# A change to a kernel

A Trainium2 kernel in raw Bass. Each change is traced through the code before it is run; then its result is given, and at the end why.

## The inputs

From the reference program:

~~~python
kernel_name = 'mk_adj_resnorm_d1_adj_r2_044b35'
_drawn_inputs = setup_inputs
def setup_inputs(seed: int=0):
    np.random.seed(seed)
    _w = jnp.asarray
    def _rec_inputs():
        import jax
        import jax.numpy as jnp
        _gk = jax.random.key(seed)
        x = -0.0005207 + 1.001 * jax.random.normal(jax.random.fold_in(_gk, 1), (4096, 128), jnp.float32)
        _a = jax.random.bernoulli(jax.random.fold_in(_gk, 2), 0.00390625, (4096, 4096))
        adj = _a.astype(jnp.int32)
        return (x, adj)
    x, adj = _rec_inputs()
    def _L0_gnn_setup():
        import jax, jax.numpy as jnp
        import numpy as np
        N = 4096
        IN_F = 128
        OUT_F = 128
        ALPHA = 0.2
        NEG_INF = -1000000000000.0
        def _xavier(key, shape, gain=1.414):
            fan_in, fan_out = (shape[0], shape[1])
            bound = gain * np.sqrt(6.0 / (fan_in + fan_out))
            return jax.random.uniform(key, shape, jnp.float32, -bound, bound)
        key = jax.random.key(seed)
        k1, k2, k3, k4 = jax.random.split(key, 4)
        inp = jax.random.normal(k1, (N, IN_F), jnp.float32)
        adj = jax.random.randint(k2, (N, N), 0, 2, jnp.int32)
        W = _xavier(k3, (IN_F, OUT_F))
        a = _xavier(k4, (2 * OUT_F, 1))
        return {'inp': inp, 'adj': adj, 'W': W, 'a': a}
    _L0_gnn_all = _L0_gnn_setup()
    _L0_gnn_in = {k: v for k, v in _L0_gnn_all.items() if k in ('W', 'a')}
    del _L0_gnn_all
    return {'x': x, 'adj': adj, 'L0_gnn_W': _L0_gnn_in['W'], 'L0_gnn_a': _L0_gnn_in['a']}
def setup_inputs(seed=0):
    import zlib
    import numpy as np
    out = dict(_drawn_inputs(seed))
    spreads = {}
    factors = {}
    for name, (base, spread) in spreads.items():
        noise = np.random.default_rng([zlib.crc32(name.encode()), seed]).standard_normal(out[name].shape)
        drawn = base * np.exp(spread * noise) if base else spread * noise
        out[name] = jnp.asarray(drawn.astype(out[name].dtype))
    for name, factor in factors.items():
        out[name] = (out[name] * factor).astype(out[name].dtype)
    return out
~~~

## The kernel

This version passes the check below. Lines that stand in the diff are not repeated here, as marked.

~~~python
from contextlib import ExitStack
import numpy as np
import concourse.bass as bass
from concourse import mybir
F32 = mybir.dt.float32
BF16 = mybir.dt.bfloat16
I32 = mybir.dt.int32
ALU = mybir.AluOpType
ACT = mybir.ActivationFunctionType
AX = mybir.AxisListType
P = 128
N = 4096
TILES = 8
ROWS = TILES * P
HALF = ROWS // 2
CHUNKS = N // ROWS
STEPS = N // P
PAIR = 2
UNITS = STEPS // PAIR
ADJ_RING = 4
BODY = ADJ_RING
TURNS = UNITS // BODY
MASK_RING = BODY
P_RING = PAIR * BODY
GROUP = 2
# ... lines 26 to 35 stand in the diff
BANK = 512
SLOT = 256
# ... lines 38 to 45 stand in the diff
            return ctx.enter_context(nc.sbuf_tensor(name, shape, dt))
        def sem(name):
            return ctx.enter_context(nc.semaphore(name))
        xT = sb("xT", [P, N])
# ... lines 50 to 58 stand in the diff
        x_pair = sb("x_pair", [P, 2])
        x_sum = sb("x_sum", [P, 1])
# ... lines 61 to 76 stand in the diff
        adj_ring = sb("adj_ring", [P, ADJ_RING, PAIR, ROWS], I32)
        mask_ring = sb("mask_ring", [P, MASK_RING, PAIR, ROWS], BF16)
        p_ring = sb("p_ring", [P, P_RING, ROWS])
        x_sb = sb("x_sb", [P, 2, ROWS])
        empty = sb("empty", [P, TILES])
        total = sb("total", [P, TILES])
        scale = sb("scale", [P, TILES])
        num = sb("num", [P, ROWS])
        h_new = sb("h_new", [P, ROWS])
        exp_h = sb("exp_h", [P, ROWS])
        part_sum = sb("part_sum", [P, ROWS])
        resid = sb("resid", [P, ROWS])
# ... lines 89 to 95 stand in the diff
        res = sb("res", [P, 2, ROWS])
        ps = ctx.enter_context(nc.psum_tensor("ps", [P, 8 * BANK], F32))
        def acc(chunk):
# ... lines 99 to 134 stand in the diff
        r_rows_ready = sem("r_rows_ready")
        r_stored = sem("r_stored")
        r_landed = sem("r_landed")
        r_raw = sem("r_raw")
        r_ready = sem("r_ready")
        hsum_summed = sem("hsum_summed")
        hsum_copied = sem("hsum_copied")
# ... lines 142 to 153 stand in the diff
        total_done = sem("total_done")
        scale_ready = sem("scale_ready")
        num_ready = sem("num_ready")
        h_new_ready = sem("h_new_ready")
        exp_ready = sem("exp_ready")
        part_ready = sem("part_ready")
        resid_ready = sem("resid_ready")
        stats_ready = sem("stats_ready")
        moments_ready = sem("moments_ready")
        var_ready = sem("var_ready")
        rstd_ready = sem("rstd_ready")
        res_ready = sem("res_ready")
        last_res_ready = sem("last_res_ready")
# ... lines 167 to 176 stand in the diff
                    sp.wait_ge(mask_ready, turn * BODY + (s - ADJ_RING + 1))
                    sp.dma_start(adj_ring[:, s], adj[bass.ds(turn * BODY + s, 1)].rearrange("u p k i -> p (u k) i")
                                 ).then_inc(adj_landed[s], 16)
            for g in range(GROUPS):
                cols = slice(g * GROUP * P, (g + 1) * GROUP * P)
                sp.wait_ge(last_res_ready, g + 1)
                sp.dma_start(out[CHUNKS - 1][:, cols], res[:, (CHUNKS - 1) % 2, cols]).then_inc(last_stored, 16)
            sp.wait_ge(last_stored, 16 * GROUPS)
        @block.gpsimd
        def _(pool):
            pool.wait_ge(xsum_done, CHUNKS)
            nc.gpsimd.tensor_tensor(x_pair[:], x_part[:, 0:2], x_part[:, 2:4], ALU.add).then_inc(xsum_added, 1)
            pool.wait_ge(xsum_added, 1)
            nc.gpsimd.tensor_tensor(x_sum[:], x_pair[:, 0:1], x_pair[:, 1:2], ALU.add).then_inc(xsum_added, 1)
            pool.wait_ge(xsum_added, 2)
            pool.wait_ge(consts_set, 1)
            nc.gpsimd.tensor_scalar(x_sum_wide[:], ones_sq[:], x_sum[:], None, ALU.mult).then_inc(xsum_spread, 1)
            def make_y(tiles):
                nc.gpsimd.tensor_tensor(y3[:, tiles, 0:P], y3[:, tiles, 0:P],
                                        f[:, tiles].unsqueeze(2).broadcast_to([P, tiles.stop - tiles.start, P]), ALU.mult
# ... lines 197 to 216 stand in the diff
                return tensor[:, tiles[0] * P:(tiles[-1] + 1) * P]
            def new_h(g, before, tiles):
                t = slice(tiles[0], tiles[-1] + 1)
                pool.wait_ge(scale_ready, g + 1)
                pool.wait_ge(num_ready, g + 1)
                if before:
                    pool.wait_ge(resid_ready, before)
                nc.gpsimd.tensor_tensor(rows_of(h_new, tiles).rearrange("p (n c) -> p n c", c=P),
                                        rows_of(num, tiles).rearrange("p (n c) -> p n c", c=P),
                                        scale[:, t].unsqueeze(2).broadcast_to([P, len(tiles), P]), ALU.mult
                                        ).then_inc(h_new_ready, 1)
            def inverse_deviation(g, before, tiles):
                t = slice(tiles[0], tiles[-1] + 1)
                pool.wait_ge(moments_ready, g + 1)
                nc.gpsimd.tensor_scalar(var_eps[:, t], moments[:, t, 1], EPS, None, ALU.add).then_inc(var_ready, 1)
                pool.wait_ge(var_ready, g + 1)
                if before:
                    pool.wait_ge(res_ready, before)
                nc.gpsimd.tensor_tensor(rstd[:, t], var_eps[:, t], power[:, t], ALU.pow).then_inc(rstd_ready, 1)
            for c in range(CHUNKS - 1):
                new_h(c, c, range(TILES))
                pool.wait_ge(part_ready, c + 1)
                if c + 2 < CHUNKS:
                    pool.dma_start(x_sb[:, c % 2], x_rows[c + 2]).then_inc(x_landed[c % 2], 16)
                inverse_deviation(c, c, range(TILES))
                pool.wait_ge(res_ready, c + 1)
                pool.dma_start(out[c], res[:, c % 2]).then_inc(stored[c % 2], 16)
            groups = [range(g * GROUP, (g + 1) * GROUP) for g in range(GROUPS)]
            for g in range(GROUPS):
                new_h(CHUNKS - 1 + g, CHUNKS - 1, groups[g])
                inverse_deviation(CHUNKS - 1 + g, CHUNKS - 1, groups[g])
            pool.wait_ge(stored[0], 32)
# ... lines 249 to 312 stand in the diff
                act.wait_ge(part_ready, CHUNKS - 1)
                for n in range(g * GROUP, (g + 1) * GROUP):
                    e = nc.scalar.activation(exp_h[:, n * P:(n + 1) * P], num[:, n * P:(n + 1) * P], ACT.Exp,
                                             scale=scale[:, n:n + 1])
                e.then_inc(exp_ready, 1)
# ... lines 318 to 372 stand in the diff
                nc.vector.tensor_scalar(empty[:, t], a[:, t, P], 0.0, None, ALU.is_equal).then_inc(empty_found, 1)
                dve.wait_ge(empty_found, g + 1)
                nc.vector.scalar_tensor_tensor(total[:, t], empty[:, t], float(N), a[:, t, P], ALU.mult, ALU.add
                                               ).then_inc(total_done, 1)
                dve.wait_ge(hsum_copied, 1)
                if before:
                    dve.wait_ge(h_new_ready, before)
                for n in tiles:
                    if n == tiles[1]:
                        dve.wait_ge(total_done, g + 1)
                        nc.vector.reciprocal(scale[:, t], total[:, t]).then_inc(scale_ready, 1)
                    u = nc.vector.scalar_tensor_tensor(num[:, n * P:(n + 1) * P], h_sum[:], empty[:, n:n + 1], a[:, n, 0:P],
                                                       ALU.mult, ALU.add)
                u.then_inc(num_ready, 1)
            def residual(g, c, tiles):
                cols = slice(tiles[0] * P, (tiles[-1] + 1) * P)
                dve.wait_ge(exp_ready, g + 1)
                dve.wait_ge(x_landed[c % 2], 16 * (c // 2 + 1))
                nc.vector.scalar_tensor_tensor(part_sum[:, cols], exp_h[:, cols], 1.0, x_sb[:, c % 2, cols], ALU.min, ALU.add
                                               ).then_inc(part_ready, 1)
                dve.wait_ge(part_ready, g + 1)
                nc.vector.scalar_tensor_tensor(resid[:, cols], h_new[:, cols], 0.0, part_sum[:, cols], ALU.max, ALU.add
                                               ).then_inc(resid_ready, 1)
            def row_moments(g, tiles):
                dve.wait_ge(resid_ready, g + 1)
                for n in tiles:
                    u = nc.vector.bn_stats(stats[:, n], resid[:, n * P:(n + 1) * P])
                u.then_inc(stats_ready, 1)
                dve.wait_ge(stats_ready, g + 1)
                for n in tiles:
                    u = nc.vector.bn_aggr(moments[:, n], stats[:, n])
                u.then_inc(moments_ready, 1)
            def normalise(c, tiles):
                for n in tiles:
                    cols = slice(n * P, (n + 1) * P)
                    u = nc.vector.tensor_scalar(res[:, c % 2, cols], resid[:, cols], moments[:, n, 0:1], rstd[:, n:n + 1],
                                                ALU.subtract, ALU.mult)
                return u
            for c in range(CHUNKS):
                rows = r[:, c * ROWS:(c + 1) * ROWS]
                if c == 1:
                    dve.wait_ge(r_landed, 16)
                for k in range(PAIR * BODY):
                    step = c * STEPS + k
                    if step == 0:
# ... lines 418 to 431 stand in the diff
                def turn_of_steps(turn, between):
                    for k in range(PAIR * BODY):
                        if k % PAIR == 0:
                            dve.wait_ge(mask_ready, turn * BODY + (c * UNITS + k // PAIR + 1))
                        dve.wait_ge(p_used, turn * (PAIR * BODY) + (c * STEPS + k - P_RING + 1))
                        weigh(rows, k, q[:, bass.ds(turn * (PAIR * BODY) + k, 1)])
                        if between:
                            between(k)
                def last_stages(k):
                    if k == RESIDUAL_AT:
                        residual(c - 1, c - 1, range(TILES))
                    if k == MOMENTS_AT:
                        row_moments(c - 1, range(TILES))
                    if k == RESULT_AT:
                        dve.wait_ge(rstd_ready, c)
# ... lines 447 to 455 stand in the diff
                    nc.vector.tensor_copy(h_sum[:], hsum_ps).then_inc(hsum_copied, 1)
            c = CHUNKS - 1
            groups = [range(g * GROUP, (g + 1) * GROUP) for g in range(GROUPS)]
            for g in range(GROUPS + 1):
                if g < GROUPS:
                    dve.wait_ge(last_sums, g + 1)
                    totals(c, c + g, c, groups[g])
                if g >= 1:
                    dve.wait_ge(rstd_ready, c + g)
                    if g == 1:
                        dve.wait_ge(stored[c % 2], 16)
                    normalise(c, groups[g - 1]).then_inc(last_res_ready, 1)
                if g < GROUPS:
                    dve.wait_ge(h_new_ready, c + g + 1)
                    residual(c + g, c, groups[g])
                    row_moments(c + g, groups[g])
        @block.tensor
        def _(pe):
            pe.wait_ge(warm_set, 1)
            for _ in range(WARMING):
                nc.tensor.matmul(warm_ps, warm[:, 0:P], warm[:], start=True, stop=True)
            pe.wait_ge(w_landed, 16)
            nc.tensor.matmul(wa_ps, wT, a_sb, start=True, stop=True).then_inc(wa_summed, 1)
            for _ in range(2):
# ... lines 480 to 506 stand in the diff
                                         start=(first and n % 2 == 0), stop=True, skip_group_check=True)
                return m
            for c in range(CHUNKS):
                if c == 1:
                    pe.wait_ge(hsum_copied, 1)
                if c >= 2:
                    pe.wait_ge(num_ready, c - 1)
# ... lines 514 to 542 stand in the diff
            c = CHUNKS - 1
            for k in range(STEPS - PAIR * BODY, STEPS - GROUPED):
                pe.wait_ge(p_ready, c * STEPS + k + 1)
                add_up(c, k, range(TILES), y3[:, k, 0:YW], False).then_inc(p_used, 1)
            for g in range(GROUPS):
                for k in range(STEPS - GROUPED, STEPS):
                    if g == 0:
                        pe.wait_ge(p_ready, c * STEPS + k + 1)
                    m = add_up(c, k, range(g * GROUP, (g + 1) * GROUP), y3[:, k, 0:YW], False)
                m.then_inc(last_sums, 1)
def kernel(x, adj, L0_gnn_W, L0_gnn_a):
    import concourse.bacc as bacc
    from concourse.bass_utils import run_bass_kernel_spmd
    x, adj, W, a = (np.asarray(v) for v in (x, adj, L0_gnn_W, L0_gnn_a))
    v = adj.reshape(CHUNKS, P, TILES, CHUNKS, P, TILES // PAIR, PAIR)
    v = np.ascontiguousarray(v.transpose(0, 3, 5, 4, 6, 2, 1)).reshape(CHUNKS * UNITS, P, PAIR, ROWS)
    arrays = {
        "x_rows": x.reshape(CHUNKS, P, ROWS),
        "x_cols": np.ascontiguousarray(x.reshape(CHUNKS, P, TILES, P).transpose(3, 0, 2, 1)).reshape(P, N),
        "packed": np.concatenate([W.T, a.reshape(2, P)[::-1].T, W, np.zeros((P, 2), np.float32), np.eye(P, dtype=np.float32)], axis=1),
        "adj": v,
    }
    nc = bacc.Bacc("TRN2", target_bir_lowering=False, num_devices=1)
    aps = [nc.dram_tensor(n, list(v.shape), mybir.dt.from_np(v.dtype), kind="ExternalInput").ap() for n, v in arrays.items()]
    out = nc.dram_tensor("out", [CHUNKS, P, ROWS], F32, kind="ExternalOutput").ap()
    r_dram = nc.dram_tensor("r_dram", [STEPS, P], F32, kind="Internal").ap()
    gat_layer(nc, *aps, out, r_dram)
    result = run_bass_kernel_spmd(nc, [arrays], core_ids=[0])
    return result.results[0]["out"].reshape(N, P)
~~~

## The check

Each version is built for the chip and then run in the instruction-level simulator with its race detector on. The run must end, and the outputs must be finite and agree with the reference within bounds. A version can fail by a data race, a semaphore race, a deadlock, NaN or inf, wrong values, a read of memory that it has not written, or a refusal by the build. The simulator fills memory that was never written with NaN and refuses most reads of bytes that still belong to an earlier tile.

## Change 1, to the kernel above

~~~diff
--- before.py
+++ after.py
@@ -26,10 +26,10 @@
 GROUPS = TILES // GROUP
 GROUPED = 8
 WARMING = 7
-HSUM_AT = 5
 TOTALS_AT = 7
 EXP_AT = 1
 RESIDUAL_AT, MOMENTS_AT, RESULT_AT = 3, 4, 6
+CUT_AT, TURN_AT, TURNED_AT = 1, 2, 7
 YW = P + 1
 HW = P + 2
 YS = 132
@@ -38,8 +38,12 @@
 ALPHA = 0.2
 LIFT = 60.0
 CUT = float(np.exp(np.float64(LIFT + 1.0)))
-STEEP = 1.0e6
+OPEN = 1.0e27
 EPS = 1e-5
+FIRST = 2 * P
+PIECES = ((0, FIRST), (FIRST, ROWS), (ROWS, 2 * ROWS), (2 * ROWS, 3 * ROWS), (3 * ROWS, 4 * ROWS))
+R_PIECES = (slice(0, FIRST), slice(FIRST, HALF), slice(HALF, ROWS))
+Y_GROUP = 4
 def gat_layer(nc, x_rows, x_cols, packed, adj, out, r_dram):
     with ExitStack() as ctx:
         def sb(name, shape, dt=F32):
@@ -50,9 +54,7 @@
         weights = sb("weights", [P, 3 * P + 4])
         wT, a_sb = weights[:, 0:P], weights[:, P:P + 2]
         w_ext, ident = weights[:, P + 2:2 * P + 4], weights[:, 2 * P + 4:3 * P + 4]
-        ones_row = sb("ones_row", [1, P])
         ones_sq = sb("ones_sq", [P, P])
-        wa = sb("wa", [P, 2])
         wa1_wide = sb("wa1_wide", [P, P])
         x_copy = sb("x_copy", [P, ROWS])
         x_part = sb("x_part", [P, CHUNKS])
@@ -61,16 +63,16 @@
         warm = sb("warm", [P, BANK], BF16)
         table_junk = sb("table_junk", [P, 1])
         x_sum_wide = sb("x_sum_wide", [P, P])
-        s2 = sb("s2", [P, STEPS])
-        s1 = sb("s1", [P, STEPS])
+        scores = sb("scores", [P, STEPS, 2])
+        s2, s1 = scores[:, :, 0], scores[:, :, 1]
         r_cols = sb("r_cols", [P, STEPS])
         r_turned_sb = sb("r_turned_sb", [STEPS, P])
-        part_max = sb("part_max", [P, 1])
-        top_one = sb("top_one", [1, 1])
+        part_max = sb("part_max", [P, 2])
+        peak = sb("peak", [P, P])
+        top = sb("top", [P, 1])
         q_bias = sb("q_bias", [P, 1])
         f_bias = sb("f_bias", [P, 1])
         q = sb("q", [P, STEPS])
-        f = sb("f", [P, STEPS])
         r = sb("r", [P, N])
         h_sum = sb("h_sum", [P, P])
         y = sb("y", [P, STEPS * YS])
@@ -89,7 +91,6 @@
         stats = sb("stats", [P, TILES, 6])
         moments = sb("moments", [P, TILES, 2])
         eps_col = sb("eps_col", [P, 1])
-        sigm_bias = sb("sigm_bias", [P, 1])
         var_eps = sb("var_eps", [P, TILES])
         power = sb("power", [P, TILES])
         rstd = sb("rstd", [P, TILES])
@@ -99,36 +100,34 @@
             half = (chunk % 2) * 4 * BANK
             return ps[:, half:half + 4 * BANK].rearrange("p (n c) -> p n c", c=SLOT)
         y3 = y[:, :].rearrange("p (t c) -> p t c", c=YS)
-        small_bank = ps[:, 3 * BANK:4 * BANK]
-        wa_ps = small_bank[:, 0:2]
-        top_ps = small_bank[:, 2:3]
-        max_ps = small_bank[0:1, P:2 * P]
-        s1_ps = ps[:, 0:ROWS]
+        f = y3[:, :, P]
+        wa_ps = ps[:, BANK:BANK + 2]
+        max_ps = ps[:, BANK:BANK + P]
+        s1_ps = (ps[:, 3 * BANK:3 * BANK + FIRST], ps[:, 3 * BANK + FIRST:4 * BANK], ps[:, 2 * BANK:3 * BANK])
         r_turned_ps = ps[0:STEPS, 4 * BANK:4 * BANK + P]
         hsum_ps = ps[:, 5 * BANK:5 * BANK + P]
         warm_ps = ps[:, 0:BANK]
         w_landed = sem("w_landed")
-        xT_landed = [sem(f"xT_landed{c}") for c in range(CHUNKS)]
+        xT_landed = [sem(f"xT_landed{c}") for c in range(len(PIECES))]
+        first_adj = [sem("first_adj0"), sem("first_adj1")]
         adj_landed = [sem(f"adj_landed{s}") for s in range(ADJ_RING)]
         x_landed = [sem("x_landed0"), sem("x_landed1")]
         stored = [sem("stored0"), sem("stored1")]
         last_stored = sem("last_stored")
         consts_set = sem("consts_set")
         wa_summed = sem("wa_summed")
-        wa_copied = sem("wa_copied")
         wa1_spread = sem("wa1_spread")
         xsum_done = sem("xsum_done")
         xsum_added = sem("xsum_added")
         xsum_spread = sem("xsum_spread")
-        s2_copied = sem("s2_copied")
+        scores_copied = sem("scores_copied")
         part_max_done = sem("part_max_done")
-        max_turned = sem("max_turned")
+        peak_set = sem("peak_set")
+        max_spread = sem("max_spread")
         top_found = sem("top_found")
-        top_spread = sem("top_spread")
         bias_ready = sem("bias_ready")
         qf_ready = sem("qf_ready")
         s1_summed = sem("s1_summed")
-        s1_copied = sem("s1_copied")
         r_cols_raw = sem("r_cols_raw")
         r_cols_cut = sem("r_cols_cut")
         r_turned = sem("r_turned")
@@ -142,12 +141,14 @@
         h_summed = sem("h_summed")
         h_copied = [sem("h_copied_even"), sem("h_copied_odd")]
         y_ready = sem("y_ready")
+        y_scaled = sem("y_scaled")
         warm_set = sem("warm_set")
         wa_set = sem("wa_set")
         first_mask = sem("first_mask")
+        second_mask = sem("second_mask")
         mask_ready = sem("mask_ready")
         p_ready = sem("p_ready")
-        half_ready = sem("half_ready")
+        piece_ready = sem("piece_ready")
         p_used = sem("p_used")
         last_sums = sem("last_sums")
         empty_found = sem("empty_found")
@@ -167,10 +168,11 @@
         block = ctx.enter_context(nc.Block())
         @block.sync
         def _(sp):
-            sp.dma_start(weights[:], packed).then_inc(w_landed, 16)
-            for c in range(CHUNKS):
-                sp.dma_start(xT[:, c * ROWS:(c + 1) * ROWS], x_cols[:, c * ROWS:(c + 1) * ROWS]).then_inc(xT_landed[c], 16)
-            for s in range(ADJ_RING):
+            for i, (lo, hi) in enumerate(PIECES):
+                sp.dma_start(xT[:, lo:hi], x_cols[:, lo:hi]).then_inc(xT_landed[i], 16)
+            for k in range(PAIR):
+                sp.dma_start(adj_ring[:, 0, k], adj[0][:, k]).then_inc(first_adj[k], 16)
+            for s in range(1, ADJ_RING):
                 sp.dma_start(adj_ring[:, s], adj[s]).then_inc(adj_landed[s], 16)
             with sp.Fori(1, CHUNKS * TURNS) as turn:
                 for s in range(BODY):
@@ -197,20 +199,13 @@
                                         ).then_inc(y_ready, 1)
             pool.wait_ge(qf_ready, 2)
             pool.wait_ge(h_copied[0], 1)
-            make_y(slice(0, 1))
-            pool.wait_ge(s2_copied, 2)
-            pool.wait_ge(h_copied[0], 2)
-            pool.wait_ge(h_copied[1], 2)
-            nc.gpsimd.tensor_copy(y3[:, :, P], f[:]).then_inc(y_ready, 1)
-            make_y(slice(1, TILES))
+            make_y(slice(0, 2))
+            make_y(slice(2, Y_GROUP))
             pool.wait_ge(r_rows_ready, 1)
             pool.dma_start(r_dram, r_turned_sb[:]).then_inc(r_stored, 16)
-            for c in range(1, CHUNKS):
-                make_y(slice(c * TILES, (c + 1) * TILES))
-                if c == 1:
-                    pool.wait_ge(r_stored, 16)
-                    r_line = r_dram.rearrange("t p -> (t p)").unsqueeze(0)
-                    pool.dma_start(r[:, ROWS:N], r_line[:, ROWS:N].broadcast_to([P, N - ROWS])).then_inc(r_landed, 16)
+            pool.wait_ge(r_stored, 16)
+            r_line = r_dram.rearrange("t p -> (t p)").unsqueeze(0)
+            pool.dma_start(r[:, ROWS:N], r_line[:, ROWS:N].broadcast_to([P, N - ROWS])).then_inc(r_landed, 16)
             for c in range(2):
                 pool.dma_start(x_sb[:, c], x_rows[c]).then_inc(x_landed[c], 16)
             def rows_of(tensor, tiles):
@@ -249,64 +244,89 @@
             pool.wait_ge(stored[1], 16)
         @block.scalar
         def _(act):
+            act.dma_start(weights[:], packed).then_inc(w_landed, 16)
             act.wait_ge(consts_set, 1)
             nc.scalar.activation(table_junk[:], eps_col[:], ACT.Exp)
             def sum_of_x(c):
-                act.wait_ge(xT_landed[c], 16)
+                if c == 0:
+                    act.wait_ge(xT_landed[0], 16)
+                act.wait_ge(xT_landed[c + 1], 16)
                 if c >= 1:
                     act.wait_ge(xsum_done, c)
                 nc.scalar.activation(x_copy[:], xT[:, c * ROWS:(c + 1) * ROWS], ACT.Identity, accum_out=x_part[:, c:c + 1]
                                      ).then_inc(xsum_done, 1)
             def copy_h(c):
                 act.wait_ge(h_summed, c + 1)
-                nc.scalar.copy(y3[:, c * TILES:(c + 1) * TILES, 0:HW], acc(c)[:, :, 0:HW]).then_inc(h_copied[1], 1)
-            for c in range(3):
-                sum_of_x(c)
+                nc.scalar.copy(y3[:, c * TILES:(c + 1) * TILES, 0:P], acc(c)[:, :, 0:P]).then_inc(h_copied[1], 1)
+            sum_of_x(0)
+            sum_of_x(1)
             copy_h(1)
+            sum_of_x(2)
             sum_of_x(3)
-            act.wait_ge(s2_copied, 2)
             copy_h(3)
+            def first_rows(piece):
+                act.wait_ge(s1_summed, piece + 1)
+                nc.scalar.activation(r[:, R_PIECES[piece]], s1_ps[piece], ACT.Exp, bias=q_bias[:], scale=-(1.0 - ALPHA)
+                                     ).then_inc(r_raw, 1)
+            act.wait_ge(bias_ready, 1)
+            first_rows(0)
+            act.wait_ge(scores_copied, CHUNKS)
+            nc.scalar.activation(q[:], s2, ACT.Exp, bias=q_bias[:], scale=1.0 - ALPHA).then_inc(qf_ready, 1)
             act.wait_ge(bias_ready, 2)
-            for half in range(2):
-                cols = slice(half * HALF, (half + 1) * HALF)
-                act.wait_ge(s1_summed, half + 1)
-                nc.scalar.activation(r[:, cols], s1_ps[:, cols], ACT.Exp, bias=q_bias[:], scale=-(1.0 - ALPHA)).then_inc(r_raw, 1)
-                if half == 0:
-                    act.wait_ge(s2_copied, 2)
-                    nc.scalar.activation(q[:], s2[:], ACT.Exp, bias=q_bias[:], scale=1.0 - ALPHA).then_inc(qf_ready, 1)
-                    nc.scalar.activation(f[:], s2[:], ACT.Exp, bias=f_bias[:], scale=ALPHA).then_inc(qf_ready, 1)
-            act.wait_ge(s1_copied, 1)
-            nc.scalar.activation(r_cols[:], s1[:], ACT.Exp, bias=q_bias[:], scale=-(1.0 - ALPHA)).then_inc(r_cols_raw, 1)
-            def mask(s, landed, count=1):
+            nc.scalar.activation(f, s2, ACT.Exp, bias=f_bias[:], scale=ALPHA).then_inc(qf_ready, 1)
+            first_rows(1)
+            first_rows(2)
+            def mask(s, landed):
                 act.wait_ge(adj_landed[s], landed)
-                nc.scalar.activation(mask_ring[:, s], adj_ring[:, s], ACT.Sigmoid,
-                                     bias=sigm_bias[:], scale=STEEP).then_inc(mask_ready, count)
+                nc.scalar.activation(mask_ring[:, s], adj_ring[:, s], ACT.Relu, scale=OPEN).then_inc(mask_ready, 1)
+            def scale_y(t, column):
+                return nc.scalar.activation(y3[:, t, 0:P], y3[:, t, 0:P], ACT.Copy, scale=column)
+            def first_y(group):
+                act.wait_ge(qf_ready, 2)
+                act.wait_ge(h_copied[0], group // 4 + 1)
+                act.wait_ge(h_copied[1], 2)
+                for t in range(group * Y_GROUP, (group + 1) * Y_GROUP):
+                    u = scale_y(t, y3[:, t, P:P + 1])
+                u.then_inc(y_scaled, 1)
             def exp_of_h(g, before, tiles):
                 cols = slice(tiles[0] * P, (tiles[-1] + 1) * P)
                 act.wait_ge(h_new_ready, g + 1)
                 if before:
                     act.wait_ge(part_ready, before)
                 nc.scalar.activation(exp_h[:, cols], h_new[:, cols], ACT.Exp).then_inc(exp_ready, 1)
-            for c in range(CHUNKS):
+            for k in range(PAIR):
+                act.wait_ge(adj_landed[1], 16)
+                m = nc.scalar.activation(mask_ring[:, 1, k], adj_ring[:, 1, k], ACT.Relu, scale=OPEN)
+                if k == 0:
+                    m.then_inc(second_mask, 1)
+                else:
+                    act.wait_ge(first_mask, PAIR)
+                    m.then_inc(mask_ready, 2)
+            first_y(1)
+            mask(2, 16)
+            first_y(2)
+            mask(3, 16)
+            first_y(3)
+            act.wait_ge(scores_copied, CHUNKS)
+            nc.scalar.activation(r_cols[:], s1, ACT.Exp, bias=q_bias[:], scale=-(1.0 - ALPHA)).then_inc(r_cols_raw, 1)
+            def adj_count(turn, s):
+                return turn * 16 if s == 0 else turn * 16 + 16
+            def turn_of_masks(turn, exp_of=None, y_groups=()):
                 for s in range(BODY):
-                    unit = c * UNITS + s
-                    if unit == 0:
-                        act.wait_ge(first_mask, PAIR)
-                        continue
-                    if unit >= MASK_RING:
-                        act.wait_ge(p_ready, PAIR * (unit - MASK_RING + 1))
-                    mask(s, 16 * (c * TURNS + 1), 2 if unit == 1 else 1)
-                def turn_of_masks(turn, exp_of=None):
-                    for s in range(BODY):
-                        act.wait_ge(p_ready, turn * (PAIR * BODY) + PAIR * (s - MASK_RING + 1))
-                        mask(s, turn * 16 + 16)
-                        if exp_of is not None and s == EXP_AT:
-                            exp_of_h(exp_of, exp_of, range(TILES))
-                if c >= 1:
-                    turn_of_masks(c * TURNS + 1, c - 1)
-                with act.Fori(c * TURNS + (2 if c >= 1 else 1), (c + 1) * TURNS) as turn:
+                    act.wait_ge(p_ready, turn * (PAIR * BODY) + PAIR * (s - MASK_RING + 1))
+                    mask(s, adj_count(turn, s))
+                    if exp_of is not None and s == EXP_AT:
+                        exp_of_h(exp_of, exp_of, range(TILES))
+                    if s in y_groups:
+                        first_y(y_groups[s])
+            turn_of_masks(1, y_groups={0: 4, 1: 5, 2: 6, 3: 7})
+            with act.Fori(2, TURNS) as turn:
+                turn_of_masks(turn)
+            for c in range(1, CHUNKS):
+                turn_of_masks(c * TURNS)
+                turn_of_masks(c * TURNS + 1, c - 1)
+                with act.Fori(c * TURNS + 2, (c + 1) * TURNS) as turn:
                     turn_of_masks(turn)
-            nc.scalar.activation(table_junk[:], eps_col[:], ACT.Exp)
             for g in range(GROUPS):
                 act.wait_ge(scale_ready, CHUNKS + g)
                 act.wait_ge(num_ready, CHUNKS + g)
@@ -318,55 +338,58 @@
         @block.vector
         def _(dve):
             nc.vector.memset(warm[:], 0.0).then_inc(warm_set, 1)
-            nc.vector.memset(ones_row[:], 1.0)
             nc.vector.memset(power[:], -0.5)
             nc.vector.memset(ones_sq[:], 1.0)
-            nc.vector.memset(sigm_bias[:], -0.5 * STEEP)
             nc.vector.memset(eps_col[:], EPS).then_inc(consts_set, 1)
             dve.wait_ge(wa_summed, 1)
-            nc.vector.tensor_copy(wa[:], wa_ps).then_inc(wa_copied, 1)
-            dve.wait_ge(wa_copied, 1)
+            nc.vector.tensor_copy(w_ext[:, P:HW], wa_ps).then_inc(wa_set, 1)
+            dve.wait_ge(wa_set, 1)
             dve.wait_ge(consts_set, 1)
-            nc.vector.tensor_copy(w_ext[:, P:HW], wa[:]).then_inc(wa_set, 1)
-            nc.vector.tensor_scalar(wa1_wide[:], ones_sq[:], wa[:, 1:2], None, ALU.mult).then_inc(wa1_spread, 1)
-            for c in (0, 2):
+            nc.vector.tensor_scalar(wa1_wide[:], ones_sq[:], w_ext[:, P + 1:HW], None, ALU.mult).then_inc(wa1_spread, 1)
+            def copy_scores(c):
                 dve.wait_ge(h_summed, c + 1)
-                nc.vector.tensor_copy(y3[:, c * TILES:(c + 1) * TILES, 0:HW], acc(c)[:, :, 0:HW]).then_inc(h_copied[0], 1)
+                nc.vector.tensor_copy(scores[:, c * TILES:(c + 1) * TILES, :], acc(c)[:, :, P:HW]).then_inc(scores_copied, 1)
+            def copy_h(c):
+                nc.vector.tensor_copy(y3[:, c * TILES:(c + 1) * TILES, 0:P], acc(c)[:, :, 0:P]).then_inc(h_copied[0], 1)
+            copy_scores(0)
+            copy_h(0)
+            copy_scores(1)
+            copy_scores(2)
+            copy_h(2)
+            dve.wait_ge(scores_copied, CHUNKS - 1)
+            nc.vector.reduce_max(part_max[:, 0:1], s2[:, 0:STEPS - TILES], AX.X).then_inc(part_max_done, 1)
+            dve.wait_ge(part_max_done, 1)
+            nc.vector.tensor_scalar(peak[:], ident, part_max[:, 0:1], None, ALU.mult).then_inc(peak_set, 1)
+            dve.wait_ge(h_summed, CHUNKS)
+            nc.vector.reduce_max(part_max[:, 1:2], acc(CHUNKS - 1)[:, :, P], AX.X).then_inc(part_max_done, 1)
+            dve.wait_ge(peak_set, 1)
+            dve.wait_ge(part_max_done, 2)
+            late_peak = nc.vector.scalar_tensor_tensor(peak[:], ident, part_max[:, 1:2], peak[:], ALU.mult, ALU.max)
+            late_peak.then_inc(peak_set, 1)
+            copy_scores(CHUNKS - 1)
+            dve.wait_ge(max_spread, 1)
+            nc.vector.reduce_max(top[:], max_ps, AX.X).then_inc(top_found, 1)
+            dve.wait_ge(top_found, 1)
+            nc.vector.tensor_scalar(q_bias[:], top[:], -(1.0 - ALPHA), LIFT, ALU.mult, ALU.add).then_inc(bias_ready, 1)
+            nc.vector.tensor_scalar(f_bias[:], top[:], -ALPHA, None, ALU.mult).then_inc(bias_ready, 1)
             def first_mask_of(k):
-                dve.wait_ge(adj_landed[0], 16)
-                nc.vector.tensor_scalar(mask_ring[:, 0, k], adj_ring[:, 0, k], 0.0, None, ALU.is_gt).then_inc(first_mask, 1)
-            early, late = slice(0, STEPS - TILES), slice(STEPS - TILES, STEPS)
-            dve.wait_ge(h_copied[0], 2)
-            dve.wait_ge(h_copied[1], 1)
-            nc.vector.tensor_copy(s2[:, early], y3[:, early, P]).then_inc(s2_copied, 1)
-            dve.wait_ge(h_summed, CHUNKS)
-            nc.vector.tensor_copy(s2[:, late], acc(CHUNKS - 1)[:, :, P]).then_inc(s2_copied, 1)
-            dve.wait_ge(s2_copied, 2)
-            nc.vector.reduce_max(part_max[:], s2[:], AX.X).then_inc(part_max_done, 1)
-            first_mask_of(0)
-            dve.wait_ge(max_turned, 1)
-            nc.vector.reduce_max(top_one[:], max_ps, AX.X).then_inc(top_found, 1)
-            first_mask_of(1)
-            dve.wait_ge(top_spread, 1)
-            nc.vector.tensor_scalar(q_bias[:], top_ps, -(1.0 - ALPHA), LIFT, ALU.mult, ALU.add).then_inc(bias_ready, 1)
-            nc.vector.tensor_scalar(f_bias[:], top_ps, -ALPHA, None, ALU.mult).then_inc(bias_ready, 1)
-            dve.wait_ge(h_copied[1], 2)
-            nc.vector.tensor_copy(s1[:], y3[:, :, YW]).then_inc(s1_copied, 1)
+                dve.wait_ge(first_adj[k], 16)
+                nc.vector.tensor_scalar(mask_ring[:, 0, k], adj_ring[:, 0, k], OPEN, 0.0, ALU.mult, ALU.max).then_inc(first_mask, 1)
             def weigh(rows, k, q_col):
                 m = mask_ring[:, (k // PAIR) % MASK_RING, k % PAIR]
-                nc.vector.scalar_tensor_tensor(p_ring[:, k % P_RING], rows, q_col, m, ALU.max, ALU.mult).then_inc(p_ready, 1)
-            for half in range(2):
-                cols = slice(half * HALF, (half + 1) * HALF)
-                dve.wait_ge(r_raw, half + 1)
+                nc.vector.scalar_tensor_tensor(p_ring[:, k % P_RING], rows, q_col, m, ALU.max, ALU.min).then_inc(p_ready, 1)
+            first_mask_of(0)
+            for piece, cols in enumerate(R_PIECES):
+                dve.wait_ge(r_raw, piece + 1)
                 nc.vector.tensor_scalar(r[:, cols], r[:, cols], CUT, None, ALU.min).then_inc(r_ready, 1)
-                if half == 0:
+                if piece == 0:
                     dve.wait_ge(qf_ready, 1)
                     dve.wait_ge(first_mask, 1)
-                dve.wait_ge(r_ready, half + 1)
+                dve.wait_ge(r_ready, piece + 1)
+                last = piece == len(R_PIECES) - 1
                 nc.vector.scalar_tensor_tensor(p_ring[:, 0, cols], r[:, cols], q[:, 0:1], mask_ring[:, 0, 0, cols],
-                                               ALU.max, ALU.mult).then_inc((half_ready, p_ready)[half], 1)
-            dve.wait_ge(r_cols_raw, 1)
-            nc.vector.tensor_scalar(r_cols[:], r_cols[:], CUT, None, ALU.min).then_inc(r_cols_cut, 1)
+                                               ALU.max, ALU.min).then_inc(p_ready if last else piece_ready, 1)
+            first_mask_of(1)
             def totals(c, g, before, tiles):
                 a = acc(c)
                 t = slice(tiles[0], tiles[-1] + 1)
@@ -418,14 +441,15 @@
                         continue
                     if step == 1:
                         dve.wait_ge(first_mask, 2)
-                    if step % PAIR == 0:
+                    elif step == PAIR:
+                        dve.wait_ge(second_mask, 1)
+                    elif step == PAIR + 1:
+                        dve.wait_ge(mask_ready, 2)
+                    elif step % PAIR == 0:
                         dve.wait_ge(mask_ready, step // PAIR + 1)
                     if step >= P_RING:
                         dve.wait_ge(p_used, step - P_RING + 1)
                     weigh(rows, k, q[:, k:k + 1])
-                    if step == 1:
-                        dve.wait_ge(r_turned, 1)
-                        nc.vector.tensor_copy(r_turned_sb[:], r_turned_ps).then_inc(r_rows_ready, 1)
                     if c >= 1 and k == TOTALS_AT:
                         dve.wait_ge(p_used, c * STEPS)
                         totals(c - 1, c - 1, c - 1, range(TILES))
@@ -447,9 +471,15 @@
                         if c - 1 >= 2:
                             dve.wait_ge(stored[(c - 1) % 2], 16 * ((c - 1) // 2))
                         normalise(c - 1, range(TILES)).then_inc(res_ready, 1)
-                if c >= 1:
-                    turn_of_steps(1, last_stages)
-                with dve.Fori(2 if c >= 1 else 1, TURNS) as turn:
+                def turn_rows(k):
+                    if k == CUT_AT:
+                        dve.wait_ge(r_cols_raw, 1)
+                        nc.vector.tensor_scalar(r_cols[:], r_cols[:], CUT, None, ALU.min).then_inc(r_cols_cut, 1)
+                    if k == TURNED_AT:
+                        dve.wait_ge(r_turned, 1)
+                        nc.vector.tensor_copy(r_turned_sb[:], r_turned_ps).then_inc(r_rows_ready, 1)
+                turn_of_steps(1, last_stages if c >= 1 else turn_rows)
+                with dve.Fori(2, TURNS) as turn:
                     turn_of_steps(turn, None)
                 if c == 0:
                     dve.wait_ge(hsum_summed, 1)
@@ -480,27 +510,34 @@
                 nc.tensor.matmul(warm_ps, warm[:, 0:P], warm[:], start=True, stop=True)
             pe.wait_ge(wa_set, 1)
             for c in range(CHUNKS):
-                pe.wait_ge(xT_landed[c], 16)
+                if c == 0:
+                    pe.wait_ge(xT_landed[0], 16)
+                else:
+                    pe.wait_ge(xT_landed[c + 1], 16)
                 if c >= 2:
                     pe.wait_ge(h_copied[c % 2], 1)
+                    pe.wait_ge(scores_copied, c - 1)
                 for n in range(TILES):
                     t = c * TILES + n
+                    if t * P == FIRST:
+                        pe.wait_ge(xT_landed[1], 16)
                     m = nc.tensor.matmul(acc(c)[:, n, 0:HW], xT[:, t * P:(t + 1) * P], w_ext, start=True, stop=True)
                 m.then_inc(h_summed, 1)
             pe.wait_ge(wa1_spread, 1)
             pe.wait_ge(h_copied[0], 2)
-            for quarter in range(4):
-                cols = slice(quarter * HALF // 2, (quarter + 1) * HALF // 2)
-                m = nc.tensor.matmul(s1_ps[:, cols], wa1_wide[:], xT[:, cols], start=True, stop=True)
-                if quarter % 2 == 1:
-                    m.then_inc(s1_summed, 1)
-                if quarter == 1:
-                    pe.wait_ge(part_max_done, 1)
-                    nc.tensor.transpose(max_ps, part_max[:], ident).then_inc(max_turned, 1)
-                if quarter == 2:
-                    pe.wait_ge(consts_set, 1)
-                    pe.wait_ge(top_found, 1)
-                    nc.tensor.matmul(top_ps, ones_row[:], top_one[:], start=True, stop=True).then_inc(top_spread, 1)
+            pe.wait_ge(scores_copied, 3)
+            def sum_rows(piece):
+                lo, hi = R_PIECES[piece].start, R_PIECES[piece].stop
+                for at in range(lo, hi, FIRST):
+                    m = nc.tensor.matmul(s1_ps[piece][:, at - lo:at - lo + FIRST], wa1_wide[:], xT[:, at:at + FIRST],
+                                         start=True, stop=True)
+                m.then_inc(s1_summed, 1)
+            sum_rows(0)
+            pe.wait_ge(consts_set, 1)
+            pe.wait_ge(peak_set, 2)
+            nc.tensor.matmul(max_ps, ones_sq[:], peak[:], start=True, stop=True).then_inc(max_spread, 1)
+            sum_rows(1)
+            sum_rows(2)
             def add_up(c, k, tiles, y_tile, first):
                 for n in tiles:
                     m = nc.tensor.matmul(acc(c)[:, n, 0:YW], p_ring[:, k % P_RING, n * P:(n + 1) * P], y_tile,
@@ -514,29 +551,38 @@
                 for k in range(PAIR * BODY):
                     tiles = range(TILES)
                     if c == 0 and k == 0:
+                        pe.wait_ge(y_ready, 1)
+                        pe.wait_ge(top_found, 1)
+                        for piece in range(2):
+                            pe.wait_ge(piece_ready, piece + 1)
+                            add_up(c, k, range(2 * piece, 2 * piece + 2), y3[:, k, 0:YW], True)
+                        pe.wait_ge(r_raw, 3)
+                        tiles = range(TILES // 2, TILES)
+                    if c == 0 and k == 2:
                         pe.wait_ge(y_ready, 2)
-                        pe.wait_ge(bias_ready, 2)
-                        pe.wait_ge(r_raw, 2)
-                        pe.wait_ge(half_ready, 1)
-                        add_up(c, k, range(TILES // 2), y3[:, k, 0:YW], True)
-                        tiles = range(TILES // 2, TILES)
-                    if c == 0 and k == 1:
-                        pe.wait_ge(y_ready, 3)
+                    if c == 0 and k == Y_GROUP:
+                        pe.wait_ge(y_scaled, 1)
                     pe.wait_ge(p_ready, c * STEPS + k + 1)
                     add_up(c, k, tiles, y3[:, k, 0:YW], k == 0).then_inc(p_used, 1)
-                    if c == 0 and k == 0:
-                        pe.wait_ge(r_cols_cut, 1)
-                        pe.wait_ge(h_copied[1], 2)
-                        nc.tensor.transpose(r_turned_ps, r_cols[:], ident).then_inc(r_turned, 1)
-                    if c == 0 and k == HSUM_AT:
-                        pe.wait_ge(xsum_spread, 1)
-                        nc.tensor.matmul(hsum_ps, x_sum_wide[:], w_ext[:, 0:P], start=True, stop=True
-                                         ).then_inc(hsum_summed, 1)
                 if c == 0:
-                    pe.wait_ge(y_ready, CHUNKS + 2)
+                    for k in range(PAIR * BODY, 2 * PAIR * BODY):
+                        if k % Y_GROUP == 0:
+                            pe.wait_ge(y_scaled, k // Y_GROUP)
+                        pe.wait_ge(p_ready, k + 1)
+                        add_up(c, k, range(TILES), y3[:, k, 0:YW], False).then_inc(p_used, 1)
+                        if k == PAIR * BODY + TURN_AT:
+                            pe.wait_ge(r_cols_cut, 1)
+                            pe.wait_ge(h_copied[1], 2)
+                            pe.wait_ge(scores_copied, CHUNKS)
+                            nc.tensor.transpose(r_turned_ps, r_cols[:], ident).then_inc(r_turned, 1)
+                            pe.wait_ge(xsum_spread, 1)
+                            nc.tensor.matmul(hsum_ps, x_sum_wide[:], w_ext[:, 0:P], start=True, stop=True
+                                             ).then_inc(hsum_summed, 1)
                 turns = TURNS - 1 if c == CHUNKS - 1 else TURNS
-                with pe.Fori(1, turns) as turn:
+                with pe.Fori(2 if c == 0 else 1, turns) as turn:
                     for k in range(PAIR * BODY):
+                        if c == 0 and k % Y_GROUP == 0:
+                            pe.wait_ge(y_scaled, turn * (PAIR * BODY // Y_GROUP) + k // Y_GROUP)
                         pe.wait_ge(p_ready, turn * (PAIR * BODY) + (c * STEPS + k + 1))
                         add_up(c, k, range(TILES), y[:, bass.ds(turn * (PAIR * BODY * YS) + k * YS, YW)], False
                                ).then_inc(p_used, 1)
~~~

### Trace

1. The hunks in order.
- Constants: `HSUM_AT` and `STEEP` go; `OPEN`, `PIECES`, `R_PIECES`, `Y_GROUP`, `CUT_AT`, `TURN_AT`, `TURNED_AT` come.
- SBUF: `scores` replaces `s2`/`s1`; `peak` and `top` are new; `f` becomes `y3[:, :, P]`; `wa`, `ones_row`, `sigm_bias` go.
- PSUM: `wa_ps` and `max_ps` in bank 1; `s1_ps` pieces 0 and 1 in bank 3, piece 2 in bank 2.
- Semaphores: `first_adj`, `scores_copied`, `peak_set`, `max_spread`, `y_scaled`, `second_mask`, `piece_ready` new.
- sync: five x pieces, unit 0 of `adj` in two halves on `first_adj`.
- gpsimd: `make_y` only for tiles 0 to 3.
- scalar: loads weights, copies h without the `s2_copied` wait, makes `f` in place, Relu masks, scales y groups 1 to 7, unit 1's mask in halves.
- vector: scores, peak, top, three r pieces, `min` in `weigh`.
- tensor: one broadcast matmul for the maximum, three row pieces, transpose and hsum moved into turn 1.

2. Mask arithmetic. `OPEN`=1e27 and `CUT`=e^61≈3.1e26. r is capped at `CUT`; q is at most about e^60, because its bias holds -0.8·top. `min(max(r,q), 1e27)` keeps the weight and `min(…,0)` gives 0. Relu(1e27·adj) is 0 or 1e27, which fits bf16's range. This matches the old product.

3. The maximum. `peak` is diag(part_max) for the early tiles, then the elementwise max with diag of the late ones. Off the diagonal it stays 0. `ones_sq.T @ peak` puts each row's maximum in every partition, and `reduce_max` gives top (at least when the top is positive, as scores of this spread give). The in-place `peak` update waits `peak_set` 1. Closed.

4. Does `f` inside y get read before it is written? `make_y` and `first_y` wait `qf_ready` 2, which is q and f. The h copies write only columns 0:P, so column P is not overwritten. PE reads `YW`=129 columns, 0 to P. Closed.

5. y counts. `first_y(1)` gives `y_scaled` 1; PE asks 1 at k=4, 2 at k=8, 3 at k=12, and in turn 2 asks 4 and 5, in turn 3 asks 6 and 7. Groups 4 to 7 are scaled by ACT in turn 1. ACT there waits `p_ready` 2, 4, 6, 8; DVE reaches 8 in its first turn, needing no `p_used` because `P_RING`=8. No cycle.

6. Rows via DRAM. DVE cuts `r_cols` after step 9. ACT produces it before any `p_ready` wait. PE transposes after k=10, which needs `p_ready` 11; DVE waits for `r_turned` only after step 15, and step 15 needs `p_used` 8. No cycle.

7. `adj_landed` counts. Slot 0's first load goes to `first_adj`, so turn t's load brings `adj_landed[0]` to 16t, as `adj_count` asks; slots 1 to 3 stand at 16t+16. Closed.

8. Who frees slot 0 of `adj_ring`? The SP loop, turn 1, s=0, waits `mask_ready` ≥ 1·4+(0-4+1)=1 and then overwrites `adj_ring[:, 0]`. Readers of the old contents are DVE's `first_mask_of(0)` and `first_mask_of(1)`, which increment only `first_mask`. The first increment of `mask_ready` is in ACT's unit 1 code:
`m = nc.scalar.activation(mask_ring[:, 1, k], adj_ring[:, 1, k], ACT.Relu, scale=OPEN)`
then, for k=1, `act.wait_ge(first_mask, PAIR)` and `m.then_inc(mask_ready, 2)`.
Does the wait hold back the increment? The activation `m` is issued by the first line, and the wait stands after it in ACT's stream. `then_inc` attaches the increment to `m`, which fires when `m` completes. The wait therefore delays only what follows: `first_y(1)`, `mask(2)`. `mask_ready` goes 0→2 with no dependence on `first_mask`.

9. Is there another path from DVE's read to SP's DMA? Before `m`, ACT waited on `s1_summed` 3, `bias_ready` 2, `scores_copied` 4, `adj_landed[1]`. On DVE all of those precede `first_mask_of(0)`; PE's `sum_rows` needs `peak_set` 2, also earlier. SP has no further wait before that DMA. `first_mask_of(1)` stands after all three r pieces on DVE, while ACT needs only two activations after `r_raw` 3. So the DMA write of unit 4 into `adj_ring[:, 0, 1]` and DVE's read of unit 0 there are unordered. In the old code the `first_mask` wait came before `mask(1)` was issued, which did order them. The half k=0 is likewise unordered against the DMA. In simulated time the read may well end first, but nothing enforces it.

10. PSUM bank sharing. The old ACT code held `copy_h(3)` behind `s2_copied` 2. Now `copy_h(3)` waits only `h_summed` 4 (and ACT's earlier work), and DVE after `h_summed` 4 runs `reduce_max(... acc(CHUNKS - 1)[:, :, P])` and `copy_scores(3)`. Both engines read banks 4 to 7 on all partitions, unordered. Chunk 1 is the same: ACT's `copy_h(1)` and DVE's `copy_scores(1)` both wait only for `h_summed` 2. The Trainium skill's PSUM page states that two engines on one bank and quadrant collide, reads against reads included, with wrong data.

11. Bank 3 also. `s1_ps[0]` and `s1_ps[1]` share it. ACT's `first_rows(0)` waits `s1_summed` 1 and `bias_ready` 1; PE's `sum_rows(1)` follows the max matmul with no wait. A TensorE write and a ScalarE read of bank 3 are unordered, at different columns, and the same page says the address does not matter.

12. PE reuse elsewhere. `sum_rows(0)` overwrites chunk 2's banks after `h_copied[0]` 2 and `scores_copied` 3. The k=0 sums in banks 0 and 1 wait `top_found`, which covers the read of `max_ps`; banks 2 and 3 wait `r_raw` 3. Transpose into bank 4 waits `h_copied[1]` 2 and `scores_copied` 4. These close.

13. Mask waits on DVE. Step 2 waits `second_mask` 1, step 3 `mask_ready` 2, step 4 `mask_ready` 3; each covers its writer. ACT's refill of `mask_ring` slot 0 waits `p_ready` 2. Closed.

14. Weighing. No deadlock, count error or value error was found. The misplaced wait leaves the refill of `adj_ring` slot 0 unordered with DVE's reads on every schedule, and it is a plain read/write pair in SBUF. The bank conflicts point to the same class. The forecast is a data race, most likely reported on `adj_ring`; the remaining doubt is a detector that judges by time rather than by order.

Verdict before the run: it fails with a data race (chance of passing: 8 in 100).

### Result

The version failed with a data race.

~~~text
PsumBankConflict: PSUM bank conflict (core 0): Activation READ(ps) and the earlier DVE READ(ps) both use PSUM bank 4, partitions 0-31, and nothing orders them: the earlier instruction is DVE instruction #9 and engine Activation is only synchronized with DVE instructions through #5.
Prior Instruction I-552 : DVE TensorCopy wait:S[h_summed]>=2 out=[dt.float32@scores_set+16:[[64, 128], [1, 16]]] in=[dt.float32@ps_set+2176:[[4096, 128], [256, 8], [1, 2]]]  update:S[scores_copied]++1
Current Instruction I-221 : ACT TensorCopy wait:S[h_summed]>=2 out=[dt.float32@y_set+1056:[[4224, 128], [132, 8], [1, 128]]] in=[dt.float32@ps_set+2048:[[4096, 128], [256, 8], [1, 128]]]  update:S[h_copied_odd]++1
~~~

## Trying a fix

Step 10 found it: DVE I-552, `copy_scores(1)`, and ACT I-221, `copy_h(1)`, both wait only `h_summed` 2 and read bank 4, ACT knowing DVE only through #5. ACT needs a `scores_copied` wait; chunk 3 likewise. Steps 8, 9 and 11 give siblings, mended too.

~~~diff
--- before.py
+++ after.py
@@ -104,5 +104,5 @@
         wa_ps = ps[:, BANK:BANK + 2]
         max_ps = ps[:, BANK:BANK + P]
-        s1_ps = (ps[:, 3 * BANK:3 * BANK + FIRST], ps[:, 3 * BANK + FIRST:4 * BANK], ps[:, 2 * BANK:3 * BANK])
+        s1_ps = (ps[:, 0:FIRST], ps[:, 3 * BANK + FIRST:4 * BANK], ps[:, 2 * BANK:3 * BANK])
         r_turned_ps = ps[0:STEPS, 4 * BANK:4 * BANK + P]
         hsum_ps = ps[:, 5 * BANK:5 * BANK + P]
@@ -258,4 +258,5 @@
             def copy_h(c):
                 act.wait_ge(h_summed, c + 1)
+                act.wait_ge(scores_copied, c + 1)
                 nc.scalar.copy(y3[:, c * TILES:(c + 1) * TILES, 0:P], acc(c)[:, :, 0:P]).then_inc(h_copied[1], 1)
             sum_of_x(0)
@@ -297,9 +298,10 @@
             for k in range(PAIR):
                 act.wait_ge(adj_landed[1], 16)
+                if k == 1:
+                    act.wait_ge(first_mask, PAIR)
                 m = nc.scalar.activation(mask_ring[:, 1, k], adj_ring[:, 1, k], ACT.Relu, scale=OPEN)
                 if k == 0:
                     m.then_inc(second_mask, 1)
                 else:
-                    act.wait_ge(first_mask, PAIR)
                     m.then_inc(mask_ready, 2)
             first_y(1)
~~~

`scores_copied` 2 and 4 follow every DVE read of chunks 1 and 3, and DVE reaches both counts without the ACT copy they release. Row piece 0 moves to bank 0, which `piece_ready` 1 guards before the first sums. `first_mask` 2 now precedes the activation that raises `mask_ready`; DVE needs only earlier ACT work to reach it. No cycle or changed count appears; a hidden fault in the left-out lines or another bank pair remains the doubt. Chance of passing: 85 in 100.

The patched version passed the check.

The run confirms that the patched version passes; it was not run on a chip. The patch cures the reported pair, and the `scores_copied` wait gives up the overlap of ACT's h copy with DVE's reads of the same banks, and also with the DVE work queued before those reads, such as `copy_h(0)` in the other banks. The bank 0 move and the earlier `first_mask` wait were not tested alone. That wait also holds back ACT's second half mask; one in SP before the slot 0 refill would serve too.

## Why change 1 failed

The deciding rule is on the Trainium skill's PSUM page: two engines may not access one bank and quadrant at once, reads included, even at disjoint columns. Before the change, DVE's early copies took chunk 1's score column from `y3`, not from PSUM, and ACT's `copy_h(3)` stood behind `s2_copied` 2. A chip would be harmed when the reads overlap: the page reports status 1004 and wrong data.

The trace in hindsight. The forecast was right, and step 10 decided it. Step 14 is false in "most likely reported on `adj_ring`": the report is on `ps`. The result settles step 10's chunk 1 pair only; its chunk 3 pair is removed by the same new wait. Step 9's refill of `adj_ring` slot 0 follows from the printed waits but no run shows it; the patched version lacks it, since `act.wait_ge(first_mask, PAIR)` now precedes the k=1 activation. Step 11's bank 3 pair, also not shown by a run, is absent there too: row pieces 0, 1 and 2 lie in banks 0, 3 and 2, and the first sums into bank 0 wait for `piece_ready` 1.

To carry over. When a change lets two of TensorE, VectorE and ScalarE touch the same PSUM bank and quadrant, as in splitting the evacuation of an accumulator, check that semaphores, directly or through a chain, order the two engines there, even where both only read and their columns are disjoint.
